# A change to a kernel

A Trainium2 kernel in raw Bass. Each change is traced through the code before it is run; then its result is given, and at the end why.

## The inputs

The reference program's inputs, by name, type and shape:

~~~text
x: float32 [32, 64, 128]
ctx_1024: float32 [32, 64, 128]
mask_BxSxS2_if1: int32 [32, 64, 64]
g_xattn: float32 [1]
g_ffn: float32 [1]
L0_xattn_Wq: float32 [128, 128]
L0_xattn_bq: float32 [128]
L0_xattn_Wk: float32 [128, 128]
L0_xattn_bk: float32 [128]
L0_xattn_Wv: float32 [128, 128]
L0_xattn_bv: float32 [128]
L0_xattn_Wo: float32 [128, 128]
L0_xattn_bo: float32 [128]
L0_ffn_ln_g: float32 [128]
L0_ffn_ln_b: float32 [128]
L0_ffn_Wq: float32 [128, 1024]
L0_ffn_Wk: float32 [128, 1024]
L0_ffn_Wv: float32 [128, 1024]
L0_ffn_q_scale: float32 [16, 1, 64]
L0_ffn_k_scale: float32 [16, 1, 64]
L0_ffn_Wo: float32 [1024, 128]
L0_ffn_gate_w: float32 [128, 8]
L0_ffn_gate_b: float32 [8]
L0_ffn_w1: float32 [8, 128, 512]
L0_ffn_b1: float32 [8, 512]
L0_ffn_w2: float32 [8, 512, 128]
L0_ffn_b2: float32 [8, 128]
~~~

## The kernel

This version passes the check below. Parts that the changes do not touch are left out, as marked.

~~~python
import math
from contextlib import ExitStack
import concourse.bass as bass
from concourse import mybir
F32 = mybir.dt.float32
F32R = mybir.dt.float32r
I32 = mybir.dt.int32
ALU = mybir.AluOpType
ACT = mybir.ActivationFunctionType
AX_X = mybir.AxisListType.X
P = 128
S = 64
D = 128
HX = 16
HF = 16
C = 8
INNER = 1024
E = 8
FF = 512
NK = E * FF // P
GT = 512
EPS = 1e-5
NEVER = -2.0 ** 30
NEVER_X = -2.0 ** 60
ROW_BV, ROW_G, ROW_B, ROW_QS, ROW_KS, ROW_B1, ROW_B2 = 0, 1, 2, 3, 11, 19, 51
ROWS = ROW_B2 + E
C_ID, C_CAUSAL, C_PAR, C_PAIR, C_VM, C_END = 0, 128, 192, 194, 202, 458
def gated_block(nc, consts, x, ctx_in, mask, g_xattn, g_ffn, xwq, xbq, xwk, xbk, xwv, xbv, xwo, xbo,
                ln_g, ln_b, wq, wk, wv, q_scale, k_scale, wo, gate_w, gate_b, w1, b1, w2, b2, out):
    B = x.shape[0]
    TILES = B * S // P
    GROUPS = B * S // GT
    PER = GT // P
# ... lines 34 to 37 left out
    gates_dram = nc.dram_tensor("gates_dram", (GROUPS, E * GT), F32).ap()
    def row(v):
        return v.rearrange("(a d) -> a d", a=1)
    def ge(eng, sem, value):
        if not isinstance(value, int) or value > 0:
            eng.wait_ge(sem, value)
    with ExitStack() as stack:
        def sb(name, shape, dt=F32):
            return stack.enter_context(nc.sbuf_tensor(name, shape, dt))
        def psum(name, shape):
            return stack.enter_context(nc.psum_tensor(name, shape, F32))
        def sem(name):
            return stack.enter_context(nc.semaphore(name))
        def split_pair(name, shape):
            hi = sb(name + "_hi", shape, F32R)
            at = (nc.sbuf_base + 31) // 32 * 32
            whole = sb(name + "_whole", shape)
            return hi, nc.alloc_sbuf_tensor_at(name + "_lo", shape, F32R, offset=at), whole
        ps_s = psum("ps_s", [P, 2, 512])
# ... lines 57 to 59 left out
        ps_y = psum("ps_y", [P, 512])
        cst = sb("cst", [P, C_END])
        ident = cst[:, C_ID:C_ID + P]
# ... lines 63 to 67 left out
        cols = sb("cols", [P, ROWS])
# ... lines 69 to 85 left out
        w1_hi, w1_lo, w1_whole = split_pair("w1", [P, NK, P])
        w2_hi, w2_lo, w2_whole = split_pair("w2", [P, NK, D])
# ... lines 88 to 98 left out
        INB = 3
# ... lines 100 to 143 left out
        b_pT = sb("b_pT", [P, C, 2, S])
        b_aT = sb("b_aT", [P, C, 2, S])
# ... lines 146 to 148 left out
        b_n = sb("b_n", [P, D])
        b_hT = sb("b_hT", [P, P])
# ... lines 151 to 155 left out
        RING = 4
        def over(name, shape, dt=F32):
            nonlocal shared
            t = nc.alloc_sbuf_tensor_at(name, shape, dt, offset=shared)
            size = 4
            for n in shape[1:]:
                size *= n
            shared += size
            return t
# ... lines 165 to 175 left out
        wqkv_high, w1_high, w2_high = sem("wqkv_high"), sem("w1_high"), sem("w2_high")
        wqkv_low, w1_low, w2_low = sem("wqkv_low"), sem("w1_low"), sem("w2_low")
# ... lines 178 to 202 left out
        def hold(eng, sm, value):
            ge(eng, sm, value)
            if not isinstance(value, int):
                eng.sem_inc(passed, 1)
        def done(eng, product, value):
            if value > 0:
                eng.wait_ge(s[product], min(value, TILES))
        def group_done(eng, product, value):
            if value >= PER:
                eng.wait_ge(s[product], min(value, TILES) // PER)
        def landed(eng, sems, tile, each=1):
            eng.wait_ge(sems[tile % INB], 16 * each * (tile // INB + 1))
        def places(t):
            return {k: t + 1 - k for k in range(15)}, [(t + k) % 2 for k in range(LAGS)]
        def has(t, k):
            return 0 <= t - k < TILES
        def ends(t, k):
            return has(t, k) and (t - k) % PER == PER - 1
        def quarter(j):
            return slice(j * (NK // 4), (j + 1) * (NK // 4))
        def hid_bank(g, k):
            if isinstance(g, int) and g == 0 and k < RING:
                return (ps_q[:, 1, :], ps_x[:, :])[k % 2]
            return (ps_s if k % 4 < 2 else ps_t)[:, k % 2, :]
        def last_bank(c):
            return (ps_y[:, 0:P], ps_x[:, 0:P], ps_t[:, 0, 0:P], ps_t[:, 1, 0:P])[c]
        LAGS = 15
        H = NK // 2
# ... lines 231 to 233 left out
        def _(sp):
            def load(t):
                p = t % INB
                sp.dma_start(x_in[:, p, :], x_t[t * P:(t + 1) * P]).then_inc(x_ins[p], 16)
                sp.dma_start(c_in[:, p, :], c_t[t * P:(t + 1) * P]).then_inc(cm_ins[p], 16)
                for h in range(2):
                    sp.dma_start(m_in[h * S:(h + 1) * S, p, :, :], m_t[:, 2 * t:2 * t + 2, :]).then_inc(cm_ins[p], 16)
# ... lines 241 to 261 left out
            def reload(t):
                sp.wait_ge(s["x_biased"], t + 1 - INB)
                sp.wait_ge(s["x_turned"], t + 1 - INB)
                load(t)
# ... lines 266 to 271 left out
            for j in range(4):
                two = slice(2 * j, 2 * j + 2)
                sp.dma_start(w2_whole[:, quarter(j), :], w2[two].rearrange("e (c p) d -> p (e c) d", p=P)).then_inc(w2_in[j], 16)
            for t in range(INB + 2, TILES):
                reload(t)
            def send(g):
                sp.wait_ge(s["g_copied"], g + 1)
                sp.dma_start(gates_dram[g].rearrange("(p t) -> p t", t=P), gT[:, g, :]).then_inc(gT_out, 16)
            def gate_row(g, e):
                if g > 0:
                    sp.wait_ge(out_done, g * E + (e + 1 - E))
                sp.dma_start(gate_rows[:, e, :], gates_dram[g, e * GT:(e + 1) * GT].partition_broadcast(P)).then_inc(gate_row_in[e], 16)
            def store(g):
                sp.wait_ge(out_ready, g * PER + PER)
                sp.dma_start(out_t[:, bass.ts(g, PER), :], y_all[:, bass.ts(g, PER * D)]
                             .rearrange("p (t d) -> p t d", d=D)).then_inc(stored, 16)
# ... lines 288 to 308 left out
        def _(pool):
            for tile, v in ((bo_b, xbo), (g_b, ln_g), (b_b, ln_b), (gate_bb, gate_b)):
                pool.dma_start(tile[:, :], v.partition_broadcast(P)).then_inc(bcast_in, 16)
            def low(lo, whole, hi, part, high_made, count, made):
                pool.wait_ge(high_made, count)
                pool.tensor_tensor(lo[:, part, :], whole[:, part, :], hi[:, part, :].bitcast(F32), ALU.subtract).then_inc(made, 1)
            def keep_x(tile):
                landed(pool, x_ins, tile)
                done(pool, "x1_made", tile - 1)
                pool.tensor_tensor(x_keep[:, tile % 2, :], x_in[:, tile % INB, :], tg_bo[:, :], ALU.add).then_inc(s["x_biased"], 1)
            def keep_bias(g):
                pool.wait_ge(setup_late, 2)
                done(pool, "a_normed", g * PER + PER)
                x = x1_all[:, bass.ts(g, PER * D)].rearrange("p (t d) -> p t d", d=D)
                pool.tensor_tensor(x, x, tg_b[:, :].unsqueeze(1).to_broadcast([P, PER, D]), ALU.add).then_inc(x1_biased, 1)
            def body(t):
# ... lines 325 to 372 left out
                if has(t, 9):
                    done(pool, "h_high", n[9])
                    pool.tensor_tensor(h_lo[:, bass.ts(t - 9, P)], b_hT[:, :], h_hi[:, bass.ts(t - 9, P)].bitcast(F32),
                                      ALU.subtract).then_inc(s["h_low"], 1)
                if has(t, 6):
                    done(pool, "b_maxed", n[6])
# ... lines 379 to 386 left out
                if has(t, 8):
                    done(pool, "b_scaled", n[8])
                    pool.tensor_copy(h_hi[:, bass.ts(t - 8, P)], b_hT[:, :]).then_inc(s["h_high"], 1)
                if has(t, 2):
                    landed(pool, cm_ins, t - 2, 3)
                    pool.tensor_scalar(x_bias[:, at[2], :, :], m_in[:, (t - 2) % INB, :, :], 0.0, NEVER_X, ALU.is_equal,
                                       ALU.mult)
                if ends(t, 11):
                    group_done(pool, "g_sum_inv", n[11])
                    pool.tensor_tensor(gates[:, (t - 11) // PER, :, :], b_ge[:, :, :], b_gr[:, :].unsqueeze(1).to_broadcast([P, E, PER]),
                                       ALU.mult).then_inc(s["g_done"], 1)
                if t == 19:
                    keep_bias(1)
                if has(t, 2) and t > 2:
                    keep_x(t - 2)
                if has(t, 1):
                    done(pool, "x_rstd", n[1])
                    pool.tensor_scalar(x_n[:, :], x_in[:, (t - 1) % INB, :], x_mv[:, 0:1], x_ln[:, 1:2], ALU.subtract,
                                      ALU.mult).then_inc(s["x_normed"], 1)
                if t == 1:
                    pool.wait_ge(cst_in, 16)
                    pool.tensor_tensor(half_mask[:, :], pair_mask[:, 0:C // 2], pair_mask[:, C // 2:C], ALU.add).then_inc(half_made, 1)
                if t == 22:
                    done(pool, "b_moments", TILES)
                    pool.tensor_tensor(b_ln[:, 0:1], b_mv[:, 1:2], eps2[:, 0:1], ALU.add).then_inc(s["b_log_var"], 1)
                    done(pool, "b_log_var", TILES)
                    pool.tensor_tensor(b_ln[:, 1:2], b_ln[:, 0:1], eps2[:, 3:4], ALU.pow).then_inc(s["b_rstd"], 1)
                if t == 4:
                    low(wqkv_lo, wqkv, wqkv_hi, slice(1, 2), wqkv_high, 2, wqkv_low)
                if has(t, 4):
                    done(pool, "a_rstd", n[4])
                    pool.tensor_scalar(a_n[:, :], x1_all[:, bass.ts(t - 4, D)], a_mv[:, 0:1], a_ln[:, 1:2], ALU.subtract,
                                      ALU.mult).then_inc(s["a_normed"], 1)
            for t in range(TILES + LAGS - 1):
                body(t)
            keep_bias(3)
            def deviation(g):
                ge(pool, y_mvs, g * PER + PER)
                pool.tensor_tensor(y_v[:, :], y_mv[:, :, 1], eps2[:, 0:1].to_broadcast([P, PER]), ALU.add).then_inc(y_vs, 1)
                ge(pool, y_vs, g + 1)
                pool.tensor_tensor(y_r[:, :], y_v[:, :], eps2[:, 3:4].to_broadcast([P, PER]), ALU.pow).then_inc(y_rs, 1)
# ... lines 428 to 430 left out
        def _(act):
# ... lines 432 to 436 left out
            def high(hi, whole, part, loaded, made):
                act.wait_ge(loaded, 16)
                act.copy(hi[:, part, :], whole[:, part, :]).then_inc(made, 1)
            def round_act(g, k):
                if isinstance(g, int) and g == 0:
                    ge(act, hid_used, k + 1 - RING)
                else:
                    act.wait_ge(hid_used, g * NK + (k + 1 - RING))
                ge(act, hid_done, g * NK + (k + 1))
                act.copy(hid_hi[:, k % RING, :], hid[:, k % RING, :]).then_inc(hi_act, 1)
            def gelu(g, k):
                ge(act, hid_ps, g * NK + (k + 1))
                if isinstance(g, int) and g == 0:
                    ge(act, lo_done, k + 1 - RING)
                else:
                    act.wait_ge(lo_done, g * NK + (k + 1 - RING))
                act.activation(hid[:, k % RING, :], hid_bank(g, k), ACT.Gelu_apprx_tanh,
                               bias=cols[:, ROW_B1 + k:ROW_B1 + k + 1]).then_inc(hid_done, 1)
            def body(t):
                n, at = places(t)
# ... lines 457 to 462 left out
                if has(t, 3):
                    done(act, "x_projected", n[3])
                    act.activation(xq_T[:, :, :].rearrange("p b q -> p (b q)"), ps_x[:, 0:P], ACT.Identity,
                                   bias=bqk[:, 0:1]).then_inc(s["xq_copied"], 1)
                if t == 3:
                    act.wait_ge(xw_turned, 2)
                    act.copy(xwT[:, 3, :], ps_s[:, 1, 0:P]).then_inc(xw_copied, 1)
                if has(t, 6):
                    done(act, "k_sumsq", n[6])
                    act.activation(a_lnss[:, 1, :], a_ss[:, 1, :], ACT.Ln, bias=eps2[:, 2:3]).then_inc(s["k_log"], 1)
                    done(act, "k_log", n[6])
                    act.activation(a_r[:, 1, :], a_lnss[:, 1, :], ACT.Exp, scale=-0.5).then_inc(s["k_rnorm"], 1)
                if t == 24:
                    gelu(0, 3)
                if has(t, 6):
                    done(act, "q_turned", n[6])
                    act.copy(flat(a_qT), flat(ps_t)).then_inc(s["q_copied"], 1)
                if has(t, 4):
                    done(act, "x_shifted", n[4])
# ... lines 482 to 484 left out
                if t in (5, 6):
                    high(w1_hi, w1_whole, quarter(2 * (t - 5)), w1_in[2 * (t - 5)], w1_high)
                if t in (7, 8):
                    high(w2_hi, w2_whole, quarter(2 * (t - 7)), w2_in[2 * (t - 7)], w2_high)
                if has(t, 3):
                    act.activation(xk_T[:, :, :].rearrange("p b k -> p (b k)"), ps_x[:, P:2 * P], ACT.Identity,
                                   bias=bqk[:, 1:2]).then_inc(s["xk_copied"], 1)
                if t == 26:
                    round_act(0, 3)
                if has(t, 8) and t < TILES + 7:
                    done(act, "b_moments", n[8])
                    act.activation(b_ln[:, 0:1], b_mv[:, 1:2], ACT.Ln, bias=eps2[:, 0:1]).then_inc(s["b_log_var"], 1)
                    done(act, "b_log_var", n[8])
                    act.activation(b_ln[:, 1:2], b_ln[:, 0:1], ACT.Exp, scale=-0.5).then_inc(s["b_rstd"], 1)
                if t == 23:
                    gelu(0, 1)
                if has(t, 6):
                    done(act, "k_turned", n[6])
                    act.copy(flat(a_kT), flat(ps_t)).then_inc(s["k_copied"], 1)
                if has(t, 5):
                    done(act, "q_projected", n[5])
                    act.activation(a_sq[:, :, :].rearrange("p h d -> p (h d)"), flat(ps_q), ACT.Square).then_inc(s["q_squared"], 1)
                if t == 23:
                    gelu(0, 2)
                if has(t, 7):
                    done(act, "b_probs_turned", n[7])
                    act.copy(b_pT[:, :, :, :].rearrange("p c h q -> p (c h q)"), flat(ps_t)).then_inc(s["b_probs_copied"], 1)
                if ends(t, 10) and t < TILES + 9:
                    group_done(act, "g_shifted", n[10])
                    act.activation(flat(b_ge), flat(b_ge), ACT.Exp).then_inc(s["g_exped"], 1)
                if ends(t, 14) and t < TILES + 13:
                    group_done(act, "g_turned", n[14])
                    act.copy(gT[:, (t - 14) // PER, :], ps_y[0:E * PER, 0:P]).then_inc(s["g_copied"], 1)
                if has(t, 2):
                    done(act, "x_turned", n[2])
                    act.copy(ctxT[:, :, :, :], ps_x[:, P:2 * P].rearrange("p (b k) -> p b k", b=2).unsqueeze(2)
                             .to_broadcast([P, 2, 2, S]))
                    act.copy(xnT[:, :], ps_x[:, 0:P]).then_inc(s["xn_copied"], 1)
                if has(t, 5):
                    done(act, "q_sumsq", n[5])
                    act.activation(a_lnss[:, 0, :], a_ss[:, 0, :], ACT.Ln, bias=eps2[:, 2:3]).then_inc(s["q_log"], 1)
                    done(act, "q_log", n[5])
                    act.activation(a_r[:, 0, :], a_lnss[:, 0, :], ACT.Exp, scale=-0.5).then_inc(s["q_rnorm"], 1)
                if t == 29:
                    gelu(0, 7)
                if has(t, 4):
                    done(act, "x_probs_turned", n[4])
                    act.copy(x_pT[:, :, :, :, :].rearrange("p b j h q -> p (b j h q)"), flat(ps_t)).then_inc(s["x_probs_copied"], 1)
                if has(t, 1):
                    done(act, "x_moments", n[1])
                    act.activation(x_ln[:, 0:1], x_mv[:, 1:2], ACT.Ln, bias=eps2[:, 0:1]).then_inc(s["x_log_var"], 1)
                    done(act, "x_log_var", n[1])
                    act.activation(x_ln[:, 1:2], x_ln[:, 0:1], ACT.Exp, scale=-0.5).then_inc(s["x_rstd"], 1)
                if t == 1:
                    act.wait_ge(xw_turned, 1)
                    act.copy(xwT[:, 0:3, :].rearrange("p a b -> p (a b)"), ps_s[:, 0, 0:3 * P]).then_inc(xw_copied, 1)
                if t == 3:
                    high(wqkv_hi, wqkv, slice(0, 1), wqkv_in[0], wqkv_high)
                    high(wqkv_hi, wqkv, slice(1, 2), wqkv_in[1], wqkv_high)
                if t == 24:
                    gelu(0, 4)
                if t == 29:
                    round_act(0, 5)
                if t == 26:
                    gelu(0, 5)
                if has(t, 4):
                    done(act, "x_weighted", n[4])
                    act.copy(x_aT[:, :], ps_x[:, 0:P]).then_inc(s["x_attended"], 1)
                if has(t, 8):
                    done(act, "h_low", n[9])
                    done(act, "b_turned", n[8])
                    act.activation(b_hT[:, :], ps_y[:, 0:P], ACT.Identity, scale=cols[:, ROW_G:ROW_G + 1],
                                   bias=cols[:, ROW_B:ROW_B + 1]).then_inc(s["b_scaled"], 1)
                if has(t, 6):
                    done(act, "b_shifted", n[6])
                    act.activation(flat(b_p), flat(b_sh), ACT.Exp).then_inc(s["b_exped"], 1)
                if t == 23:
                    round_act(0, 1)
                if t == 22:
                    act.preload_act_table_set("gelu_apprx_tanh_and_others")
                    gelu(0, 0)
                if has(t, 6):
                    done(act, "v_projected", n[6])
                    act.copy(a_v[:, at[6], :], flat(ps_t)).then_inc(s["v_copied"], 1)
                if t == 27:
                    gelu(0, 6)
                if has(t, 4):
                    done(act, "a_moments", n[4])
                    act.activation(a_ln[:, 0:1], a_mv[:, 1:2], ACT.Ln, scale=1.0 + EPS, bias=eps2[:, 1:2]).then_inc(s["a_log_var"], 1)
                    done(act, "a_log_var", n[4])
                    act.activation(a_ln[:, 1:2], a_ln[:, 0:1], ACT.Exp, scale=-0.5).then_inc(s["a_rstd"], 1)
                if has(t, 5):
                    done(act, "k_projected", n[5])
                    act.activation(a_sq[:, :, :].rearrange("p h d -> p (h d)"), flat(ps_q), ACT.Square).then_inc(s["k_squared"], 1)
                if t in (5, 6):
                    high(w1_hi, w1_whole, quarter(2 * (t - 5) + 1), w1_in[2 * (t - 5) + 1], w1_high)
                if t in (7, 8):
                    high(w2_hi, w2_whole, quarter(2 * (t - 7) + 1), w2_in[2 * (t - 7) + 1], w2_high)
                if t == 4:
                    act.wait_ge(cols_made, 1)
                if has(t, 4):
                    done(act, "a_turned", n[4])
                    act.activation(a_hT[:, :], ps_y[:, 0:P], ACT.Identity, scale=cols[:, ROW_G:ROW_G + 1],
                                   bias=cols[:, ROW_B:ROW_B + 1]).then_inc(s["a_scaled"], 1)
                if has(t, 7):
                    done(act, "b_weighted", n[7])
                    act.copy(b_aT[:, :, :, :], ps_s[:, :, :].rearrange("p b (c q) -> p c b q", c=C)).then_inc(s["b_attended"], 1)
            for t in range(TILES + LAGS - 1):
                body(t)
            round_act(0, 7)
            for k in range(8, NK):
                gelu(0, k)
                if k % 2 == 1:
                    round_act(0, k)
                if k == 26:
                    group_done(act, "g_turned", TILES)
                    act.copy(gT[:, GROUPS - 1, :], ps_y[0:E * PER, 0:P]).then_inc(s["g_copied"], 1)
            with act.Fori(1, GROUPS) as g:
                for k in range(NK):
                    gelu(g, k)
                    if k % 2 == 1:
                        round_act(g, k)
            act.preload_act_table_set("natural_log_exp_and_others")
            act.wait_ge(y_mvs, GROUPS * PER)
            act.activation(y_v[:, :], y_mv[:, :, 1], ACT.Ln, bias=eps2[:, 0:1]).then_inc(y_vs, 1)
            act.wait_ge(y_vs, GROUPS)
            act.activation(y_r[:, :], y_v[:, :], ACT.Exp, scale=-0.5).then_inc(y_rs, 1)
        @block.vector
        def _(dve):
            for j, e in enumerate((EPS, EPS * EPS, 1e-12, -0.5, math.e)):
                dve.memset(eps2[:, j:j + 1], e).then_inc(setup_dve, 1)
            def low(lo, whole, hi, part, high_made, count, made):
                dve.wait_ge(high_made, count)
                dve.tensor_tensor(lo[:, part, :], whole[:, part, :], hi[:, part, :].bitcast(F32), ALU.subtract).then_inc(made, 1)
            def round_dve(g, k, first):
                ge(dve, hid_done, g * NK + (k + 1))
                if first:
                    ge(dve, hid_used, k + 1 - RING)
                else:
                    hold(dve, hid_used, g * NK + (k + 1 - RING))
                dve.tensor_copy(hid_hi[:, k % RING, :], hid[:, k % RING, :]).then_inc(hi_dve, 1)
            def rest(g, k):
                if k % 2 == 0:
                    ge(dve, hi_dve, g * (NK // 2) + (k // 2 + 1))
                else:
                    ge(dve, hi_act, g * (NK // 2) + (k // 2 + 1))
                dve.tensor_tensor(hid_lo[:, k % RING, :], hid[:, k % RING, :], hid_hi[:, k % RING, :].bitcast(F32),
                                  ALU.subtract).then_inc(lo_done, 1)
            def weigh(g, e, first):
                ge(dve, hid_used, g * NK + (4 * e + 4))
                ge(dve, gate_row_in[e], 16 * g + 16)
                if e > 1:
                    ge(dve, acc_done, g * (E - 1) + (e - 1))
                if e == 0 and not first:
                    hold(dve, acc_done, g * (E - 1))
                o = y_T[:, :] if e == 0 else e_out[:, e % 2, :]
                dve.scalar_tensor_tensor(o, ps_q[:, e % 2, :], cols[:, ROW_B2 + e:ROW_B2 + e + 1], gate_rows[:, e, :],
                                         ALU.add, ALU.mult).then_inc(out_done, 1)
            def body(t):
                n, at = places(t)
                b_log = ps_s[:, :, :].rearrange("p a (c k) -> p (a c) k", k=S)
                if has(t, 0):
                    landed(dve, x_ins, t)
                    done(dve, "x_moments", n[1])
                    dve.bn_stats(x_stat[:, :], x_in[:, t % INB, :]).then_inc(s["x_stats"], 1)
                if has(t, 2):
                    done(dve, "xk_copied", n[2])
                    dve.tensor_tensor(xv_m[:, at[2], :, :, :], ps_x[:, 2 * P:4 * P].rearrange("p (b f) -> p b f", b=2).unsqueeze(2)
                                      .to_broadcast([P, 2, 2, P]), v_mask.unsqueeze(1).to_broadcast([P, 2, 2, P]),
                                      ALU.mult).then_inc(s["xv_masked"], 1)
                if t == 2:
                    dve.wait_ge(rows_turned, 1)
                    dve.tensor_copy(cols[:, :], ps_y[:, 0:ROWS]).then_inc(cols_made, 1)
                    dve.wait_ge(cols_made, 1)
                    dve.scalar_tensor_tensor(qk_scale[:, :], cols[:, ROW_QS:ROW_QS + C], 10.0, cols[:, ROW_KS:ROW_KS + C],
                                             ALU.mult, ALU.mult).then_inc(cols_made, 1)
                    dve.tensor_copy(bv_rep[:, :], cols[:, ROW_BV:ROW_BV + 1].to_broadcast([P, P])).then_inc(cols_made, 1)
                if has(t, 0):
                    done(dve, "x_normed", n[1])
# ... lines 664 to 670 left out
                if has(t, 5):
# ... lines 672 to 675 left out
                    dve.tensor_reduce(b_mx[:, :], b_sh[:, :, :], AX_X, ALU.max).then_inc(s["b_maxed"], 1)
                if ends(t, 9) and t < TILES + 8:
                    group_done(dve, "g_exped", n[9])
                    dve.tensor_reduce(b_gs[:, :], b_ge[:, :, :].rearrange("p e c -> p c e"), AX_X, ALU.add).then_inc(s["g_summed"], 1)
                if t == 21:
                    round_dve(0, 0, True)
                if has(t, 4):
                    done(dve, "q_rnorm", n[4])
                    dve.tensor_tensor(a_qk[:, 0, :, :], ps_q[:, :, :].rearrange("p a (h d) -> p (a h) d", d=S),
                                      a_r[:, 0, :].unsqueeze(2).to_broadcast([P, HF, S]), ALU.mult).then_inc(s["q_normed"], 1)
                if ends(t, 9) and t < TILES + 8:
                    group_done(dve, "g_summed", n[9])
                    dve.reciprocal(b_gr[:, :], b_gs[:, :]).then_inc(s["g_sum_inv"], 1)
                if t == 23:
                    rest(0, 2)
                if has(t, 2):
                    done(dve, "x_scored", n[2])
                    for i in range(2):
                        last = dve.tensor_tensor(x_sh[:, i * C:(i + 1) * C, :].rearrange("p (b c) k -> p b c k", b=2),
                                                 ps_s[:, i, :].rearrange("p (b c k) -> p b c k", b=2, k=S),
                                                 x_bias[:, at[2], :, :].unsqueeze(2).to_broadcast([P, 2, C // 2, S]), ALU.add)
                    last.then_inc(s["x_masked"], 1)
                if t in (18, 19, 20, 21):
                    q = t - 18
                    low(w1_lo, w1_whole, w1_hi, quarter(q), w1_high, q + 1, w1_low)
                if has(t, 3):
                    done(dve, "x_out", n[3])
                    dve.scalar_tensor_tensor(x1_all[:, bass.ts(t - 3, D)], ps_x[:, P:2 * P], tanh_g[:, 0:1], x_keep[:, at[3], :], ALU.mult,
                                             ALU.add).then_inc(s["x1_made"], 1)
                if has(t, 7):
                    done(dve, "g_projected", n[7])
                    dve.tensor_tensor(b_gl[:, (t - 7) // PER % 2, :, (t - 7) % PER], ps_y[:, 0:E], gate_bb[:, :], ALU.add).then_inc(s["g_biased"], 1)
                if has(t, 3):
                    done(dve, "x1_made", n[3])
                    dve.bn_stats(a_stat[:, :], x1_all[:, bass.ts(t - 3, D)]).then_inc(s["a_stats"], 1)
                    done(dve, "a_stats", n[3])
                    dve.bn_aggr(a_mv[:, :], a_stat[:, :]).then_inc(s["a_moments"], 1)
                if has(t, 2):
                    done(dve, "x_masked", n[2])
                    dve.tensor_reduce(x_mx[:, :], x_sh[:, :, :], AX_X, ALU.max).then_inc(s["x_maxed"], 1)
                if t in (18, 19, 20, 21):
                    q = t - 18
                    low(w2_lo, w2_whole, w2_hi, quarter(q), w2_high, q + 1, w2_low)
                if t == 2:
                    dve.wait_ge(tanh_made, 1)
                    dve.wait_ge(bcast_in, 64)
                    dve.tensor_scalar(tg_g[:, :], g_b[:, :], tanh_g[:, 1:2], None, ALU.mult).then_inc(setup_late, 1)
                    dve.tensor_scalar(tg_b[:, :], b_b[:, :], tanh_g[:, 1:2], None, ALU.mult).then_inc(setup_late, 1)
                    dve.wait_ge(rows_turned, 2)
                    dve.tensor_tensor(bo_b[:, :], ps_y[:, 0:D], bo_b[:, :], ALU.add).then_inc(bias_made, 1)
                    dve.wait_ge(bias_made, 1)
                    dve.tensor_scalar(tg_bo[:, :], bo_b[:, :], tanh_g[:, 0:1], None, ALU.mult).then_inc(bias_made, 1)
# ... lines 728 to 743 left out
                                      ALU.max).then_inc(s["g_maxed"], 1)
                if has(t, 6):
                    done(dve, "b_out", n[6])
                    dve.bn_stats(b_stat[:, :], ps_y[:, 0:D]).then_inc(s["b_stats"], 1)
                if has(t, 6):
                    done(dve, "b_stats", n[6])
                    dve.bn_aggr(b_mv[:, :], b_stat[:, :]).then_inc(s["b_moments"], 1)
                if t == 25:
                    rest(0, 3)
                if has(t, 2):
                    done(dve, "x_exped", n[2])
                    dve.tensor_reduce(x_sum[:, :], x_sh[:, :, :], AX_X, ALU.add).then_inc(s["x_summed"], 1)
                if t == 21:
                    round_dve(0, 2, True)
                if has(t, 6):
                    done(dve, "b_rstd", n[6])
                    dve.tensor_scalar(b_n[:, :], ps_y[:, 0:D], b_mv[:, 0:1], b_ln[:, 1:2], ALU.subtract,
                                      ALU.mult).then_inc(s["b_normed"], 1)
                if t == 22:
                    rest(0, 1)
# ... lines 764 to 775 left out
            def accumulate(g, e, first):
                ge(dve, out_done, g * E + (e + 1))
                if e > 1:
                    ge(dve, acc_done, g * (E - 1) + (e - 1))
                if e == E - 1 and not first:
                    hold(dve, yT_ps, g)
                o = y_S if e == E - 1 else y_T
                dve.tensor_tensor(o[:, :], y_T[:, :], e_out[:, e % 2, :], ALU.add).then_inc(acc_done, 1)
            def statistics(g, c, y):
                if c == 0 and not isinstance(g, int):
                    ge(dve, yT_ps, g + 1)
                dve.bn_stats(y_stat[:, c, :], y).then_inc(y_stats, 1)
                hold(dve, y_stats, g * PER + (c + 1))
                dve.bn_aggr(y_mv[:, c, :], y_stat[:, c, :]).then_inc(y_mvs, 1)
            def scale(g, c, y):
                ge(dve, y_mvs, g * PER + (c + 1))
                dve.scalar_tensor_tensor(y_g[:, c, :], y, y_mv[:, c, 0:1], tg_g[:, :],
                                         ALU.subtract, ALU.mult).then_inc(y_norm, 1)
            def finish(g, c):
                if c == 0:
                    ge(dve, x1_biased, g + 1)
                    ge(dve, y_rs, g + 1)
                hold(dve, y_norm, g * PER + (c + 1))
                dve.scalar_tensor_tensor(y_all[:, bass.ts(g * PER + c, D)], y_g[:, c, :], y_r[:, c:c + 1],
                                         x1_all[:, bass.ts(g * PER + c, D)], ALU.mult, ALU.add).then_inc(out_ready, 1)
# ... lines 801 to 855 left out
        def _(pe):
            pe.wait_ge(cst_in, 16)
            def split_mm(o, l_hi, l_lo, r_hi, r_lo, start=True, stop=True):
                pe.matmul(o, l_hi, r_hi, start=start, stop=False)
                pe.matmul(o, l_hi, r_lo, start=False, stop=False)
                return pe.matmul(o, l_lo, r_hi, start=False, stop=stop)
            def hidden(g, k):
                if isinstance(g, int) and g == 0:
                    if k == 0:
                        done(pe, "h_low", PER)
                    if k % (NK // 4) == 0:
                        pe.wait_ge(w1_low, k // (NK // 4) + 1)
                    if k == 0:
                        done(pe, "k_normed", TILES)
                    if k == 1:
                        done(pe, "x1_made", TILES)
                    if k in (2, 3):
                        pe.wait_ge(hid_done, k - 1)
                    if k in (4, 5):
                        done(pe, "b_attended", TILES)
                    if k in (6, 7):
                        done(pe, "b_probs_copied", TILES)
                        done(pe, "v_copied", TILES)
                        done(pe, "k_copied", TILES)
                    if k >= 2 * RING:
                        pe.wait_ge(hid_done, k + 1 - RING)
                else:
                    pe.wait_ge(hid_done, g * NK + (k + 1 - RING))
                tok = bass.ts(g, GT)
                split_mm(hid_bank(g, k), w1_hi[:, k, :], w1_lo[:, k, :], h_hi[:, tok], h_lo[:, tok]).then_inc(hid_ps, 1)
            def second(g, j, first):
                e = j // 4
                if first and j % (NK // 4) == 0:
                    pe.wait_ge(w2_low, j // (NK // 4) + 1)
                if first and j == 0:
                    done(pe, "k_normed", TILES)
# ... lines 892 to 899 left out
            def transposes(of):
                for c in range(C):
                    last = pe.transpose(ps_t[:, c // 4, (c % 4) * P:(c % 4 + 1) * P], of(c), ident)
                return last
            def x_block(c):
                b, j = c // 4, c % 4
                return (j // 2) * C + b * 4 + 2 * (j % 2)
            def project(ps, j, a):
                for k in range(2):
                    w = slice(k * 512, (k + 1) * 512)
                    last = split_mm(ps[:, k, :], a_hi[:, a, :], a_lo[:, a, :], wqkv_hi[:, j, w], wqkv_lo[:, j, w])
                return last
            def body(t):
# ... lines 913 to 920 left out
                if has(t, 6):
                    done(pe, "b_probs_copied", n[7])
                    project(ps_t, 2, at[6]).then_inc(s["v_projected"], 1)
                if t == 23:
                    hidden(0, 5)
                if t == 4:
                    pe.wait_ge(xw_copied, 2)
# ... lines 928 to 930 left out
                if has(t, 8):
                    done(pe, "b_scaled", n[8])
                    pe.matmul(ps_y[:, 0:E], b_hT[:, :], gate_ws[:, :], start=True, stop=True).then_inc(s["g_projected"], 1)
                if t == 5:
                    pe.wait_ge(wqkv_low, 2)
                if has(t, 5):
                    done(pe, "q_normed", n[5])
                    project(ps_q, 1, at[5]).then_inc(s["k_projected"], 1)
                if has(t, 7):
                    done(pe, "x_masked", n[3])
                    done(pe, "b_causal", n[6])
                    for c in range(C):
                        for h in range(2):
                            for b in range(2):
                                last = pe.matmul(ps_s[h * S:(h + 1) * S, b, c * S:(c + 1) * S],
                                                 a_v[b * S:(b + 1) * S, at[7], (2 * c + h) * S:(2 * c + h + 1) * S],
                                                 b_pT[b * S:(b + 1) * S, h * (C // 2) + c // 2, c % 2, :], start=True, stop=True)
                    last.then_inc(s["b_weighted"], 1)
                if t == 4:
                    pe.wait_ge(bias_made, 1)
                if has(t, 4):
                    done(pe, "a_normed", n[4])
                    pe.transpose(ps_y[:, 0:P], a_n[:, :], ident).then_inc(s["a_turned"], 1)
                if t == 22:
                    hidden(0, 2)
                if t == 2:
                    pe.wait_ge(xw_copied, 1)
                if has(t, 2):
                    done(pe, "xn_copied", n[2])
                    pe.matmul(ps_x[:, 0:P], xwT[:, 0, :], xnT[:, :], start=True, stop=True)
                    pe.matmul(ps_x[:, P:2 * P], xwT[:, 1, :], ctxT[:, :, 0, :], start=True, stop=True)
                    for b in range(2):
                        last = pe.matmul(ps_x[:, (2 + b) * P:(3 + b) * P], ctxT[:, b, :, :].rearrange("p a k -> p (a k)"),
                                         xwT[:, 2, :], start=True, stop=True)
                    last.then_inc(s["x_projected"], 1)
                if t == 2:
                    pe.wait_ge(rows_in, 16 * 8)
                    pe.transpose(ps_s[:, 1, 0:P], xw[:, 3, :], ident).then_inc(xw_turned, 1)
                    pe.transpose(ps_y[:, 0:ROWS], rows[:, :], cst[0:ROWS, C_ID:C_ID + ROWS]).then_inc(rows_turned, 1)
                if t == 26:
                    hidden(0, 6)
                if has(t, 5):
                    done(pe, "v_copied", n[6])
                    transposes(lambda c: a_qk[:, 0, 2 * c:2 * c + 2, :].rearrange("p h d -> p (h d)")).then_inc(s["q_turned"], 1)
                if t == 21:
                    hidden(0, 0)
                if t == 7:
                    pe.wait_ge(small_in, 32)
                if has(t, 7):
                    done(pe, "g_biased", n[8])
                    done(pe, "b_attended", n[7])
                    for c in range(C):
                        last = pe.matmul(ps_y[:, 0:D], b_aT[:, c, :, :].rearrange("p b q -> p (b q)"), wo_s[:, c, :],
                                         start=(c == 0), stop=(c == C - 1))
                    last.then_inc(s["b_out"], 1)
# ... lines 986 to 993 left out
                    project(ps_q, 0, at[4]).then_inc(s["q_projected"], 1)
                if t == 26:
                    hidden(0, 7)
                if ends(t, 13) and t < TILES + 12:
                    done(pe, "b_normed", n[7])
                    done(pe, "g_biased", n[9])
                    group_done(pe, "g_copied", n[14])
                    group_done(pe, "g_done", n[13])
                    pe.transpose(ps_y[0:E * PER, 0:P], gates[:, (t - 13) // PER, :, :].rearrange("p e c -> p (e c)"), ident).then_inc(s["g_turned"], 1)
                if has(t, 6):
                    done(pe, "k_copied", n[5])
                    done(pe, "b_probs", n[6])
                    transposes(lambda c: b_pn[:, 2 * c:2 * c + 2, :].rearrange("p b k -> p (b k)")).then_inc(s["b_probs_turned"], 1)
                if t == 22:
                    hidden(0, 3)
                if has(t, 5):
                    done(pe, "k_copied", n[5])
                    done(pe, "q_scaled", n[5])
                    for d in range(C // 2):
                        for b in range(2):
                            for r in range(2):
                                for h in range(2):
                                    c = 2 * d + r
                                    o = ps_s[r * S:(r + 1) * S, h, d * P + b * S:d * P + (b + 1) * S]
                                    last = pe.matmul(o, a_qT[h * S:(h + 1) * S, c, b * S:(b + 1) * S],
                                                     a_kT[h * S:(h + 1) * S, c, b * S:(b + 1) * S], start=True, stop=True)
                    last.then_inc(s["b_scored"], 1)
                if t == 21:
                    hidden(0, 1)
                if has(t, 1):
                    landed(pe, cm_ins, t - 1, 3)
                    done(pe, "xv_masked", n[2])
                    done(pe, "x_normed", n[1])
                    pe.transpose(ps_x[:, 0:P], x_n[:, :], ident)
                    pe.transpose(ps_x[:, P:2 * P], c_in[:, (t - 1) % INB, :], ident).then_inc(s["x_turned"], 1)
                if has(t, 3):
                    done(pe, "b_probs_copied", n[6])
                    done(pe, "x_probs", n[3])
                    transposes(lambda c: x_sh[:, x_block(c):x_block(c) + 2, :].rearrange("p c k -> p (c k)")).then_inc(s["x_probs_turned"], 1)
                if t == 22:
                    hidden(0, 4)
                if has(t, 7):
                    group_done(pe, "g_copied", n[13])
                    done(pe, "b_normed", n[7])
                    pe.transpose(ps_y[:, 0:P], b_n[:, :], ident).then_inc(s["b_turned"], 1)
                if t == 23:
                    second(0, 0, True)
                if t == 2:
                    pe.wait_ge(xw_copied, 2)
                if has(t, 2):
                    done(pe, "b_causal", n[5])
                    done(pe, "xk_masked", n[2])
                    for b in range(2):
                        for i in range(2):
                            of = slice(i * S, (i + 1) * S)
                            last = pe.matmul(ps_s[:, i, b * 4 * S:(b + 1) * 4 * S], xq_m[of, b, :, :].rearrange("p h q -> p (h q)"),
                                             xk_m[of, b, :, :].rearrange("p c k -> p (c k)"), start=True, stop=True)
                    last.then_inc(s["x_scored"], 1)
                if t == 2:
                    pe.wait_ge(cols_made, 3)
                    pe.matmul(ps_y[:, 0:D], bv_rep[:, :], xwT[:, 3, :], start=True, stop=True).then_inc(rows_turned, 1)
                if has(t, 3):
                    done(pe, "x_probs_copied", n[3])
# ... lines 1057 to 1070 left out
            LAG = 3
            def turn_sum(g):
                ge(pe, acc_done, g * (E - 1) + (E - 1))
                for c in range(PER):
                    last = pe.transpose(ps_y[:, c * P:(c + 1) * P], y_S[:, c * P:(c + 1) * P], ident)
                last.then_inc(yT_ps, 1)
            def experts(g, first):
                for k in range(8 if first else 0, NK):
# ... lines 1079 to 1083 left out
                    if k == 24 and first:
                        done(pe, "b_normed", TILES)
                        done(pe, "g_biased", TILES)
                        group_done(pe, "g_done", TILES)
                        pe.transpose(ps_y[0:E * PER, 0:P], gates[:, GROUPS - 1, :, :].rearrange("p e c -> p (e c)"), ident).then_inc(s["g_turned"], 1)
                    if k == 7 and not first:
                        turn_sum(g - 1)
# ... lines 1091 to 1097 left out
            for c in range(PER):
                pe.wait_ge(last_sum, c + 1)
                pe.transpose(last_bank(c), y_S[:, c * P:(c + 1) * P], ident).then_inc(last_T, 1)
_INS = ['x', 'ctx_1024', 'mask_BxSxS2_if1', 'g_xattn', 'g_ffn', 'L0_xattn_Wq', 'L0_xattn_bq', 'L0_xattn_Wk', 'L0_xattn_bk',
        'L0_xattn_Wv', 'L0_xattn_bv', 'L0_xattn_Wo', 'L0_xattn_bo', 'L0_ffn_ln_g', 'L0_ffn_ln_b', 'L0_ffn_Wq', 'L0_ffn_Wk',
        'L0_ffn_Wv', 'L0_ffn_q_scale', 'L0_ffn_k_scale', 'L0_ffn_Wo', 'L0_ffn_gate_w', 'L0_ffn_gate_b', 'L0_ffn_w1',
        'L0_ffn_b1', 'L0_ffn_w2', 'L0_ffn_b2']
def _constants(np):
    t = np.zeros((P, C_END), np.float32)
    i = np.arange(P)
    t[i, C_ID + i] = 1.0
    t[:, C_CAUSAL:C_CAUSAL + S] = np.where(np.arange(S)[None, :] <= (i % S)[:, None], 0.0, NEVER)
    head = i // (D // HX)
    for h in range(2):
        t[:, C_PAR + h] = (head % 2 == h) / np.sqrt(np.float32(D // HX))
        t[:, C_VM + h * P:C_VM + (h + 1) * P] = (head % 2 == h)[None, :] & ((head // 2 % 2)[None, :] == (i // S)[:, None])
    for c in range(C):
        t[:, C_PAIR + c] = head // 2 == c
    return t
def kernel(**inputs):
# ... lines 1118 to 1123 left out
    args = [nc.dram_tensor("in_constants_dram", (P, C_END), _mybir.dt.float32, kind="ExternalInput").ap()]
    for name in _INS:
        a = _np.ascontiguousarray(inputs[name])
        arrays[f"in_{name}_dram"] = a
        args.append(nc.dram_tensor(f"in_{name}_dram", a.shape, _mybir.dt.from_np(a.dtype), kind="ExternalInput").ap())
    out = nc.dram_tensor("out_0_dram", inputs["x"].shape, _mybir.dt.float32, kind="ExternalOutput").ap()
# ... lines 1130 to 1133 left out
~~~

## The check

Each version is built for the chip and then run in the instruction-level simulator with its race detector on. The run must end, and the outputs must be finite and agree with the reference within bounds. A version can fail by a data race, a semaphore race, a deadlock, NaN or inf, wrong values, a read of memory that it has not written, or a refusal by the build. The simulator fills memory that was never written with NaN and refuses most reads of bytes that still belong to an earlier tile. The race detector takes semaphore waits and drains, with what follows from them, as order. Queue order serves between TensorE's matmuls and transposes, except in the row-tile case below; on another engine it does not order a compute instruction's write after an earlier compute instruction's read, whatever the distance. It also counts as data races, when nothing orders them, two engines on one PSUM bank and 32-partition quadrant, reads included; two matmuls from different row tiles of one tiling mode into one bank and quadrant; and two Pool instructions in which different Q7 cores both read or both write the same 16 partitions, the cores being counted from each operand's start partition. A wait on an engine's compute instruction covers its earlier compute instructions. Most reads of SBUF or PSUM bytes last written under another tensor's name are refused, padding included.

## Change 1, to the kernel above

~~~diff
--- before.py
+++ after.py
@@ -406,10 +406,10 @@
                 if t == 1:
                     pool.wait_ge(cst_in, 16)
                     pool.tensor_tensor(half_mask[:, :], pair_mask[:, 0:C // 2], pair_mask[:, C // 2:C], ALU.add).then_inc(half_made, 1)
-                if t == 22:
-                    done(pool, "b_moments", TILES)
+                if t in (21, 22):
+                    done(pool, "b_moments", t - 6)
                     pool.tensor_tensor(b_ln[:, 0:1], b_mv[:, 1:2], eps2[:, 0:1], ALU.add).then_inc(s["b_log_var"], 1)
-                    done(pool, "b_log_var", TILES)
+                    done(pool, "b_log_var", t - 6)
                     pool.tensor_tensor(b_ln[:, 1:2], b_ln[:, 0:1], eps2[:, 3:4], ALU.pow).then_inc(s["b_rstd"], 1)
                 if t == 4:
                     low(wqkv_lo, wqkv, wqkv_hi, slice(1, 2), wqkv_high, 2, wqkv_low)
@@ -491,13 +491,11 @@
                                    bias=bqk[:, 1:2]).then_inc(s["xk_copied"], 1)
                 if t == 26:
                     round_act(0, 3)
-                if has(t, 8) and t < TILES + 7:
+                if has(t, 8) and t < TILES + 6:
                     done(act, "b_moments", n[8])
                     act.activation(b_ln[:, 0:1], b_mv[:, 1:2], ACT.Ln, bias=eps2[:, 0:1]).then_inc(s["b_log_var"], 1)
                     done(act, "b_log_var", n[8])
                     act.activation(b_ln[:, 1:2], b_ln[:, 0:1], ACT.Exp, scale=-0.5).then_inc(s["b_rstd"], 1)
-                if t == 23:
-                    gelu(0, 1)
                 if has(t, 6):
                     done(act, "k_turned", n[6])
                     act.copy(flat(a_kT), flat(ps_t)).then_inc(s["k_copied"], 1)
@@ -506,6 +504,11 @@
                     act.activation(a_sq[:, :, :].rearrange("p h d -> p (h d)"), flat(ps_q), ACT.Square).then_inc(s["q_squared"], 1)
                 if t == 23:
                     gelu(0, 2)
+                if t == 22:
+                    done(act, "h_low", n[9])
+                    done(act, "b_turned", n[8])
+                    act.activation(b_hT[:, :], ps_y[:, 0:P], ACT.Identity, scale=cols[:, ROW_G:ROW_G + 1],
+                                   bias=cols[:, ROW_B:ROW_B + 1]).then_inc(s["b_scaled"], 1)
                 if has(t, 7):
                     done(act, "b_probs_turned", n[7])
                     act.copy(b_pT[:, :, :, :].rearrange("p c h q -> p (c h q)"), flat(ps_t)).then_inc(s["b_probs_copied"], 1)
@@ -550,22 +553,27 @@
                 if has(t, 4):
                     done(act, "x_weighted", n[4])
                     act.copy(x_aT[:, :], ps_x[:, 0:P]).then_inc(s["x_attended"], 1)
-                if has(t, 8):
+                if has(t, 8) and t != 22:
                     done(act, "h_low", n[9])
                     done(act, "b_turned", n[8])
                     act.activation(b_hT[:, :], ps_y[:, 0:P], ACT.Identity, scale=cols[:, ROW_G:ROW_G + 1],
                                    bias=cols[:, ROW_B:ROW_B + 1]).then_inc(s["b_scaled"], 1)
+                if t == 21:
+                    done(act, "b_weighted", n[7])
+                    act.copy(b_aT[:, :, :, :], ps_s[:, :, :].rearrange("p b (c q) -> p c b q", c=C)).then_inc(s["b_attended"], 1)
                 if has(t, 6):
                     done(act, "b_shifted", n[6])
                     act.activation(flat(b_p), flat(b_sh), ACT.Exp).then_inc(s["b_exped"], 1)
                 if t == 23:
                     round_act(0, 1)
-                if t == 22:
+                if t == 21:
                     act.preload_act_table_set("gelu_apprx_tanh_and_others")
-                    gelu(0, 0)
                 if has(t, 6):
                     done(act, "v_projected", n[6])
                     act.copy(a_v[:, at[6], :], flat(ps_t)).then_inc(s["v_copied"], 1)
+                if t == 21:
+                    gelu(0, 0)
+                    gelu(0, 1)
                 if t == 27:
                     gelu(0, 6)
                 if has(t, 4):
@@ -586,7 +594,7 @@
                     done(act, "a_turned", n[4])
                     act.activation(a_hT[:, :], ps_y[:, 0:P], ACT.Identity, scale=cols[:, ROW_G:ROW_G + 1],
                                    bias=cols[:, ROW_B:ROW_B + 1]).then_inc(s["a_scaled"], 1)
-                if has(t, 7):
+                if has(t, 7) and t != 21:
                     done(act, "b_weighted", n[7])
                     act.copy(b_aT[:, :, :, :], ps_s[:, :, :].rearrange("p b (c q) -> p c b q", c=C)).then_inc(s["b_attended"], 1)
             for t in range(TILES + LAGS - 1):
@@ -643,6 +651,9 @@
             def body(t):
                 n, at = places(t)
                 b_log = ps_s[:, :, :].rearrange("p a (c k) -> p (a c) k", k=S)
+                if t == 20:
+                    for q in range(1, 4):
+                        low(w2_lo, w2_whole, w2_hi, quarter(q), w2_high, q + 1, w2_low)
                 if has(t, 0):
                     landed(dve, x_ins, t)
                     done(dve, "x_moments", n[1])
@@ -695,8 +706,8 @@
                                                  ps_s[:, i, :].rearrange("p (b c k) -> p b c k", b=2, k=S),
                                                  x_bias[:, at[2], :, :].unsqueeze(2).to_broadcast([P, 2, C // 2, S]), ALU.add)
                     last.then_inc(s["x_masked"], 1)
-                if t in (18, 19, 20, 21):
-                    q = t - 18
+                if t in (18, 19):
+                    q = 2 * (t - 18)
                     low(w1_lo, w1_whole, w1_hi, quarter(q), w1_high, q + 1, w1_low)
                 if has(t, 3):
                     done(dve, "x_out", n[3])
@@ -713,9 +724,9 @@
                 if has(t, 2):
                     done(dve, "x_masked", n[2])
                     dve.tensor_reduce(x_mx[:, :], x_sh[:, :, :], AX_X, ALU.max).then_inc(s["x_maxed"], 1)
-                if t in (18, 19, 20, 21):
-                    q = t - 18
-                    low(w2_lo, w2_whole, w2_hi, quarter(q), w2_high, q + 1, w2_low)
+                if t in (18, 19):
+                    q = 2 * (t - 18) + 1
+                    low(w1_lo, w1_whole, w1_hi, quarter(q), w1_high, q + 1, w1_low)
                 if t == 2:
                     dve.wait_ge(tanh_made, 1)
                     dve.wait_ge(bcast_in, 64)
@@ -750,6 +761,8 @@
                     dve.bn_aggr(b_mv[:, :], b_stat[:, :]).then_inc(s["b_moments"], 1)
                 if t == 25:
                     rest(0, 3)
+                if t == 19:
+                    low(w2_lo, w2_whole, w2_hi, quarter(0), w2_high, 1, w2_low)
                 if has(t, 2):
                     done(dve, "x_exped", n[2])
                     dve.tensor_reduce(x_sum[:, :], x_sh[:, :, :], AX_X, ALU.add).then_inc(s["x_summed"], 1)
@@ -946,13 +959,13 @@
                                                  a_v[b * S:(b + 1) * S, at[7], (2 * c + h) * S:(2 * c + h + 1) * S],
                                                  b_pT[b * S:(b + 1) * S, h * (C // 2) + c // 2, c % 2, :], start=True, stop=True)
                     last.then_inc(s["b_weighted"], 1)
+                if t == 22:
+                    hidden(0, 3)
                 if t == 4:
                     pe.wait_ge(bias_made, 1)
                 if has(t, 4):
                     done(pe, "a_normed", n[4])
                     pe.transpose(ps_y[:, 0:P], a_n[:, :], ident).then_inc(s["a_turned"], 1)
-                if t == 22:
-                    hidden(0, 2)
                 if t == 2:
                     pe.wait_ge(xw_copied, 1)
                 if has(t, 2):
@@ -1000,12 +1013,18 @@
                     group_done(pe, "g_copied", n[14])
                     group_done(pe, "g_done", n[13])
                     pe.transpose(ps_y[0:E * PER, 0:P], gates[:, (t - 13) // PER, :, :].rearrange("p e c -> p (e c)"), ident).then_inc(s["g_turned"], 1)
+                if t == 21:
+                    hidden(0, 1)
+                if t == 21:
+                    group_done(pe, "g_copied", n[13])
+                    done(pe, "b_normed", n[7])
+                    pe.transpose(ps_y[:, 0:P], b_n[:, :], ident).then_inc(s["b_turned"], 1)
+                if t == 21:
+                    hidden(0, 2)
                 if has(t, 6):
                     done(pe, "k_copied", n[5])
                     done(pe, "b_probs", n[6])
                     transposes(lambda c: b_pn[:, 2 * c:2 * c + 2, :].rearrange("p b k -> p (b k)")).then_inc(s["b_probs_turned"], 1)
-                if t == 22:
-                    hidden(0, 3)
                 if has(t, 5):
                     done(pe, "k_copied", n[5])
                     done(pe, "q_scaled", n[5])
@@ -1018,8 +1037,6 @@
                                     last = pe.matmul(o, a_qT[h * S:(h + 1) * S, c, b * S:(b + 1) * S],
                                                      a_kT[h * S:(h + 1) * S, c, b * S:(b + 1) * S], start=True, stop=True)
                     last.then_inc(s["b_scored"], 1)
-                if t == 21:
-                    hidden(0, 1)
                 if has(t, 1):
                     landed(pe, cm_ins, t - 1, 3)
                     done(pe, "xv_masked", n[2])
@@ -1032,7 +1049,7 @@
                     transposes(lambda c: x_sh[:, x_block(c):x_block(c) + 2, :].rearrange("p c k -> p (c k)")).then_inc(s["x_probs_turned"], 1)
                 if t == 22:
                     hidden(0, 4)
-                if has(t, 7):
+                if has(t, 7) and t != 21:
                     group_done(pe, "g_copied", n[13])
                     done(pe, "b_normed", n[7])
                     pe.transpose(ps_y[:, 0:P], b_n[:, :], ident).then_inc(s["b_turned"], 1)
~~~

### Trace

1. The diff, in order:
- Pool: the `b_log_var`/`b_rstd` block runs at t = 21 and 22 and touches `b_ln`.
- ACT: its own Ln/Exp pair stops one tile earlier, and `gelu(0, 1)` leaves t = 23.
- ACT t = 22: the `b_hT` copy (`b_scaled`, reads `ps_y`) moves up, directly before the `b_pT` copy.
- ACT t = 21: the `b_aT` copy (`b_attended`, reads `ps_s`) moves up before `b_exped`. The table preload moves to t = 21. `gelu(0, 0)` and `gelu(0, 1)` follow `v_copied`.
- DVE: the w1 lows run at t = 18, 19 and the w2 lows at t = 19, 20.
- PE t = 21: order becomes `hidden(0, 1)`, `b_turned`, `hidden(0, 2)`, then `b_probs_turned`. At t = 22 `hidden(0, 3)` follows `b_weighted`.

2. Sizes. `keep_bias(3)` closes the last group and `PER` is 4, so TILES is 16 and GROUPS 4. `places` gives n[k] = t + 1 - k, and `done` clips to 16. Parts of `body` on PE, DVE and Pool are left out.

3. `b_ln`: do two writers race? ACT now covers tiles 0..13 (t = 8..21). Pool does tile 14 with `done(pool, "b_moments", 15)` and tile 15 with 16. DVE increments `b_moments` to 15 after its `b_normed` 14, which waited for `b_rstd` 14. The wait therefore covers the old readers of `b_ln` and ACT's last writes. The values 15 and 16 of `b_log_var` come from Pool only and cannot meet ACT's wait for 14. The add and the pow have a semaphore wait between them. Closed.

4. Can Pool's t = 21 block arrive too late? DVE at t = 20 waits for `b_rstd` 15. Earlier in t = 21, Pool waits for `h_high` 13 (its own, t = 20), `b_maxed` 16 (DVE t = 20, before that wait) and `b_scaled` 14 (ACT t = 21). `b_scaled` 14 needs `b_turned` 14 and `h_low` 13, and both precede. The printed lines show no cycle.

5. DVE lows. w1: t = 18 gives q = 0, then q = 1; t = 19 gives 2, then 3. w2: q = 0 at t = 19, then 1, 2, 3 at t = 20. Each waits for `w1_high` or `w2_high` at q + 1, which ACT finishes at t = 6 and t = 8. `w1_low` and `w2_low` still climb in quarter order, before `hidden` and `second` wait on them. Closed.

6. ACT at t = 21: `b_attended` 15 used to follow `v_copied` 16. PE's `b_out` waits for `b_attended` 15, so that wait also covered the read of `ps_t` by the `a_v` copy. Does `b_probs_turned` 16 now overwrite `ps_t` too early? Its own waits are `k_copied` 16 and `b_probs` 16, neither after `v_copied`. But PE now issues `hidden(0, 2)` before it, with `pe.wait_ge(hid_done, k - 1)`, value 1. `gelu(0, 0)` supplies that after `v_copied` on ACT. A wait on an engine's compute instruction covers its earlier compute instructions, so `ps_t` is safe, and so is `a_v` for tile 15.

7. The hidden banks. `hidden(0, 2)` rewrites `ps_q[:, 1, :]` after `hid_done` 1; `hidden(0, 3)` rewrites `ps_x` after `hid_done` 2. Both gelus are on ACT at t = 21, and `hidden(0, 0)`, `hidden(0, 1)` precede them on PE without needing anything later from ACT. Closed for PSUM. What `hid` overlays in SBUF lies in left-out lines.

8. `ps_y` at t = 21: `b_out` 15, then `done(pe, "b_normed", 15)`, then `b_turned` 15. The next printed write is `g_projected` at t = 22, after `done(pe, "b_scaled", 15)`. ACT's read lies before that increment. For `b_hT` itself, `h_low` 14 covers Pool's reads and `b_turned` 15 covers PE's earlier read. Closed.

9. ACT at t = 22: what else did `b_scaled` 15 cover? Before the change ACT's order was the `b_pT` copy (`has(t, 7)`, tile 15, `b_probs_copied` 16), then the `b_hT` copy (`b_scaled` 15). Now `b_scaled` 15 comes first and the `b_pT` copy second.

10. The reader of `b_pT` is PE's `b_weighted` block, at t = 22 for tile 15. Its waits are `done(pe, "x_masked", n[3])` and `done(pe, "b_causal", n[6])`: both 16 after the clip, both DVE work up to t = 20. Neither names `b_probs_copied`. How is the copy ordered on other trips?

11. Middle trip, t = 12, tile 5: `project(ps_t, 2, ...)` under `has(t, 6)` comes earlier in the body with `done(pe, "b_probs_copied", n[7])`, value 6. That orders tile 5's copy. At t = 21, tile 14: `has(21, 6)` still holds and the wait is 15. At t = 22: `has(22, 6)` asks for tile 16 and is false, so the wait for 16 is not issued.

12. Which waits can replace it on PE before `b_weighted` 16? At t = 21 `hidden(0, 2)` needs only `hid_done` 1, ACT t = 21. At t = 22 `g_projected` waits for `b_scaled` 15, which formerly covered the copy and now precedes it on ACT. `hidden(0, 3)` with `hid_done` 2 stands after `b_weighted`, and its producer is at t = 21 anyway. `b_attended` 16 is awaited later still and depends on `b_weighted`. The printed wait for `b_probs_copied` at TILES is in `hidden` for k = 6, at t = 26.

13. So once `b_scaled` 15 is up, ACT writes `b_pT` for tile 15 while PE runs a small matmul and reads `b_pT[b * S:(b + 1) * S, ...]`. The Trainium skill's overview says engines run in parallel and synchronize only through semaphores; none joins these two. ACT's own wait, `b_probs_turned` 16, is met by PE before that, so it orders the copy only after earlier PE work. PE lines 913 to 920 and 928 to 930 are left out and not guessed at; no printed line closes the gap.

14. Remaining: the table preload at t = 21. The last Exp in `body`, for `b_exped` 16, comes before it, and ACT's printed Ln/Exp blocks have no trip at t = 22. No fault there.

15. Weighing. The `ps_t` cover was replaced by `hid_done` 1, and the `b_ln` split is ordered. The `b_pT` read-after-write for tile 15 lost its only printed cover when `b_scaled` 15 moved ahead of the copy. This is an unordered pair whatever the timing. Stale probabilities would also give wrong values, but the race detector should report first. The forecast is a data race on `b_pT` between ACT's copy and PE's `b_weighted` matmuls.

Verdict before the run: it fails with a data race (chance of passing: 9 in 100).

### Result

The version failed with a data race.

~~~text
RaceCondition: Single-core race (core 0)
WRITE(b_pT) without proper synchronization with prior op READ(b_pT) which is PE instruction #2408, but this WRITE is only synchronized with PE instructions through #2406.
Prior Instruction I-6450 :  PE Matmult wait:S[s_b_causal]>=16 out=[dt.float32@ps_s_set:[[1024, 64], [1, 64]]] in=[dt.float32@b_pT_set:[[1024, 64], [1, 64]], dt.float32@a_v_set+1024:[[2048, 64], [1, 64]]] start_tensor_calc=True stop_tensor_calc=True tile_size=(64, 64) tile_position=(0, 0) 
Current Instruction I-1714 : ACT TensorCopy wait:S[s_b_probs_turned]>=16 out=[dt.float32@b_pT_set:[[1024, 128], [1, 1024]]] in=[dt.float32@ps_t_set:[[1024, 128], [1, 1024]]]  update:S[s_b_probs_copied]++1
~~~

## Trying a fix

Steps 9 to 13 found this fault. PE #2408 is `b_weighted` for tile 15 at t = 22: `a_v` offset 1024 is `at[7]` = 1. ACT's copy follows PE only through #2406, under `b_probs_turned` 16. A repair can make PE await `b_probs_copied` 16 before reading; this keeps the early `b_scaled`.

~~~diff
--- before.py
+++ after.py
@@ -953,4 +953,5 @@
                     done(pe, "x_masked", n[3])
                     done(pe, "b_causal", n[6])
+                    done(pe, "b_probs_copied", n[7])
                     for c in range(C):
                         for h in range(2):
~~~

At t = 22 the new wait asks for 16, so the matmuls follow ACT's `b_pT` copy. On middle trips `v_projected` already waits for the same count. No printed cycle arises: the copy needs `b_probs_turned` 16 from PE at t = 21, and `b_scaled` 15 before it needs `b_turned` 15 and Pool's `h_low` 14. The main risk is a fault that the first race hid, likely in `hid` overlays or left-out PE lines. The pass remains the likelier end. Chance of passing: 84 in 100.

The patched version passed the check.

The patched version passed, which confirms the added wait; it was not run on a chip. The patch cures the fault: `b_weighted` waits for the copy that fills `b_pT`. At t = 22 PE gives up only an overlap that was never safe, and earlier trips already wait for the same count at `v_projected`. All of the change stays. Moving ACT's t = 22 `b_hT` copy back behind the `b_pT` copy would also restore the order, but undoes that move.

## Why change 1 failed

By the stated check, a wait on an engine's compute instruction covers its earlier compute instructions, not later ones. The Trainium skill's overview adds that the engines run in parallel and synchronize only through semaphores. Before the change, PE's wait for `b_scaled` 15 in `g_projected` protected the read, because ACT's `b_pT` copy stood before that increment.

A chip is exposed too: PE can multiply by the previous tile's probabilities. This was not run on one.

The trace in hindsight. Steps 9 to 12 decided it, and they hold. Recounted, n[7] at t = 22 is 16 and n[8] is 15, as used. Step 13 fits the message: the read came first in the run, so the detector names the later write. Step 10's claim that `b_causal` is DVE work rests on left-out lines, though nothing turns on it. Step 13's doubt over PE lines left out is settled by the message: they hold no wait that orders the copy. The pass of the patched version showed no fault in the other moves, such as `b_ln`, `ps_t` and `ps_y`.

To carry over. When an increment is moved ahead of another instruction on its engine, list every access that a wait on it used to cover. Check the last trip apart, where a `has(t, k)` guard may drop the explicit wait.
